# Causal multi-head attention with null keys, linear position bias and residual

A Trainium2 kernel in Tile, and a series of changes to it. Each change is traced through the code, then its result is given.

Python generators called streams trace projection, guard (row maximum), attention and output matmuls, interleaved by the stream whose `due()` is smallest. Each stream step adds a cost to `clock`, and every 800 ns of `clock` one `tick()` steps the flows that are due, in creation order; flows evacuate PSUM on the scalar and vector engines, work on the results there and on gpsimd, normalize `x` and load heads. `x` has `B` = 8 batches. Projected q, k and v, and the attention output, pass through DRAM scratch (`qscr`, `kscr`, `vscr`, `oscr`), written by flows and read back by transposing or plain DMAs. A load is ordered behind a store only if the store was traced first, and `sent` counts the traced stores. Queues named in `PIN` are held to the order of tracing, and each tag's `bufs` slots bound how many of its tiles are live.

## The inputs

The reference program's inputs, by name, type and shape:

~~~text
L0_attn_x: float32 [8, 1024, 512]
L0_attn_norm_g: float32 [512]
L0_attn_norm_b: float32 [512]
L0_attn_Wq: float32 [512, 1024]
L0_attn_Wkv: float32 [512, 2048]
L0_attn_q_scale: float32 [64]
L0_attn_k_scale: float32 [64]
L0_attn_null_kv: float32 [16, 4, 64]
L0_attn_Wout: float32 [1024, 512]
L0_ffn_attn_mask: bool [2048, 2048]
L0_ffn_Wg: float32 [512, 16]
L0_ffn_Wq: float32 [16, 512, 64]
L0_ffn_bq: float32 [16, 64]
L0_ffn_Wkv: float32 [16, 512, 128]
L0_ffn_bkv: float32 [16, 128]
L0_ffn_Wo: float32 [16, 64, 512]
L0_ffn_bo: float32 [512]
L0_ffn_ln_g: float32 [512]
L0_ffn_ln_b: float32 [512]
~~~

## The kernel

This version passes the check below.

~~~python
import collections
import math
import numpy as np
import concourse.bass as bass
import concourse.tile as tile
from concourse import mybir
from concourse._compat import with_exitstack
F32 = mybir.dt.float32
F16 = mybir.dt.float16
BF16 = mybir.dt.bfloat16
AF = mybir.ActivationFunctionType
ALU = mybir.AluOpType
AX = mybir.AxisListType
PSUM = bass.MemoryType.PSUM
DRAM = bass.MemoryType.DRAM
EPS = 1e-5
H = 16
DH = 64
N = 1024
D = 512
NQB = N // 128
NPAIR = H // 2
SX = 256.0
SZ = 8.0
SW = 256.0
SK = 16.0
SV = 16.0
LOGSP = 9.0 * math.log(2.0)
BIG = -1.0e30
NBUF = 4
PB = 4
PFB = 3
OFB = 2
KQB = 4
QNB = 3
SKEW = 3
GLEAD = 2
PLEAD = 5
FLAG = 2
GAP = 2
FBURST = 0.2
SLOT = 0.8
POOL_LO = {(1, 2)}
AUG0 = 111
PIN = ["scalar", "gpsimd"]
def _slopes():
    start = 2.0 ** (-2.0 ** (-(math.log2(H) - 3)))
    return np.array([start * start**i for i in range(H)], dtype=np.float32)
def shape_constants():
    tok = np.arange(N)
    kaug = np.zeros((64, N), np.float32)
    kaugn = np.zeros((64, 2), np.float32)
    qaug = np.zeros((H, 17, N), np.float32)
    s = _slopes() * np.float32(256.0)
    hi = s.astype(np.float16).astype(np.float32)
    lo = s - hi
    for r in range(NQB):
        for half in range(2):
            row = 47 + 2 * r + half
            kaug[row] = (tok - 128 * r) / 16.0
            kaugn[row] = (np.array([-2, -1]) - 128 * r) / 16.0
            qaug[:, row - 47] = np.where(tok[None, :] // 128 == r, (lo if half else hi)[:, None], 0.0)
    kaug[63] = SK
    kaugn[63] = SK
    kaugn = np.tile(kaugn[:, None, :], (1, H, 1)).reshape(64, 2 * H)
    pick = np.zeros((128, NQB), np.float32)
    for row in range(128):
        if (row % 64) < 48:
            pick[row, (row % 16) // 2] = 1.0
    return {
        "kaug": kaug.astype(np.float16),
        "kaugn": kaugn.astype(np.float16),
        "qaug": qaug.astype(np.float16),
        "pick": pick.astype(np.float16),
    }
class _Queue:
    def __init__(self, tc, eng):
        self.tc, self.eng, self.last = tc, eng, None
    def __getattr__(self, name):
        f = getattr(self.eng, name)
        if not callable(f):
            return f
        def call(*a, **k):
            r = f(*a, **k)
            ins = getattr(r, "ins", None)
            if ins is not None:
                if self.last is not None:
                    self.tc.add_manual_dep(
                        ins, self.last,
                        mybir.DependencyInfo(mybir.DependencyClass.NoSync, mybir.DependencyReason.DATA),
                        reason="program order")
                self.last = ins.name
            return r
        return call
class InOrder:
    def __init__(self, tc, names):
        self._nc = tc.nc
        for n in names:
            setattr(self, n, _Queue(tc, getattr(tc.nc, n)))
    def __getattr__(self, name):
        return getattr(self._nc, name)
@with_exitstack
def attention_block(ctx, tc, x, norm_g, norm_b, Wq, Wkv, q_scale, k_scale, null_kv, Wout, ln_g, ln_b,
                    kaug, kaugn, qaug, pick, out):
    nc = InOrder(tc, PIN)
    B = x.shape[0]
    const = ctx.enter_context(tc.tile_pool(name="const", bufs=1))
    pa = ctx.enter_context(tc.tile_pool(name="pa", bufs=2))
    pn = ctx.enter_context(tc.tile_pool(name="pn", bufs=2))
    pp = ctx.enter_context(tc.tile_pool(name="pp", bufs=PB))
    sm = ctx.enter_context(tc.tile_pool(name="sm", bufs=4))
    dr = ctx.enter_context(tc.tile_pool(name="dr", bufs=1, space=DRAM))
    ps_p = ctx.enter_context(tc.tile_pool(name="ps_p", bufs=2, space=PSUM))
    ps_g = ctx.enter_context(tc.tile_pool(name="ps_g", bufs=2, space=PSUM))
    ps_s = ctx.enter_context(tc.tile_pool(name="ps_s", bufs=2, space=PSUM))
    ps_o = ctx.enter_context(tc.tile_pool(name="ps_o", bufs=2, space=PSUM))
    flows = []
    gap = [1]
    sent = collections.Counter()
    class Flow:
        def __init__(self, gen):
            self.gen, self.wait, self.done = gen, 1, False
            flows.append(self)
        def step(self):
            w = next(self.gen, None)
            if w is None:
                self.done = True
                flows.remove(self)
            else:
                self.wait = w
        def finish(self):
            while not self.done:
                self.step()
    def tick():
        for f in list(flows):
            f.wait -= 1
            if f.wait <= 0 and not f.done:
                f.step()
    def cost(n):
        return max(27.0, n / 2.4) + 3.0
    def fl(ap):
        return ap.rearrange("p a b -> p (a b)")
    nc.scalar.preload_act_table_set("natural_log_exp_and_others")
    def rows(ap, width, name):
        t = const.tile([128, width], F32, name=name)
        nc.sync.dma_start(t, ap.unsqueeze(0).to_broadcast([128, width]))
        return t
    gz = rows(norm_g, D, "gz")
    bz = rows(norm_b, D, "bz")
    gl = rows(ln_g, D, "gl")
    bl = rows(ln_b, D, "bl")
    nc.vector.tensor_scalar_mul(gz, gz, SZ)
    nc.vector.tensor_scalar_mul(bz, bz, SZ)
    qks = rows(q_scale, DH, "qks")
    kss = rows(k_scale, DH, "kss")
    nc.vector.tensor_mul(qks, qks, kss)
    nc.vector.tensor_scalar_mul(qks, qks, 8.0)
    ident = const.tile([128, 128], BF16, name="ident")
    nc.gpsimd.memset(ident, 0.0)
    nc.gpsimd.affine_select(out=ident, in_=ident, pattern=[[-1, 128]], compare_op=ALU.not_equal,
                            fill=1.0, base=0, channel_multiplier=1)
    upper = const.tile([128, 128], BF16, name="upper")
    nc.gpsimd.memset(upper, BIG)
    nc.gpsimd.affine_select(out=upper, in_=upper, pattern=[[1, 128]], compare_op=ALU.is_gt,
                            fill=0.0, base=0, channel_multiplier=-1)
    gmask = const.tile([128, N], BF16, name="gmask")
    nc.gpsimd.memset(gmask[:, : N - 128], 0.0)
    nc.gpsimd.tensor_copy(gmask[:, N - 128 :], upper)
    def rsqrt(v, width, gain, tag, box):
        y = sm.tile([128, width], F32, name=tag + "y", tag=tag + "y")
        nc.scalar.activation(y, v, AF.Ln)
        nc.scalar.activation(y, y, AF.Exp, scale=-0.5)
        yield gap[0]
        t = sm.tile([128, width], F32, name=tag + "t", tag=tag + "t")
        nc.gpsimd.tensor_tensor(t, y, y, ALU.mult)
        nc.gpsimd.tensor_tensor(t, t, v, ALU.mult)
        nc.gpsimd.tensor_scalar(t, t, -0.5 * gain, 1.5 * gain, ALU.mult, ALU.add)
        nc.gpsimd.tensor_tensor(y, y, t, ALU.mult)
        box.append(y)
        yield gap[0]
    def weight(rows_, cols, name):
        return tuple(const.tile([128, rows_ // 128, cols], F16, name=name + x) for x in "hl")
    def split_weight(w, pool, src, cols, o, chunks, ahead):
        for c in chunks:
            st = pool.tile([128, 512], F32, name="wst", tag="wst", bufs=7)
            nc.sync.dma_start(st, src[c * 128 : (c + 1) * 128, cols])
            ahead.append((w, c, o, st))
    def split_chunk(w, c, o, st, eng):
        hi, lo = w[0][:, c, o : o + 512], w[1][:, c, o : o + 512]
        nc.scalar.activation(hi, st, AF.Copy, scale=SW)
        eng.scalar_tensor_tensor(lo, st, SW, hi, ALU.mult, ALU.subtract)
    wk, wv, wq = weight(D, 1024, "wk"), weight(D, 1024, "wv"), weight(D, 1024, "wq")
    wo = weight(1024, D, "wo")
    def nulls():
        nkv = null_kv.rearrange("h (n s) d -> s (h n) d", s=2)
        nk = wp.tile([32, DH], F32, name="nk", tag="nk", bufs=2)
        nc.sync.dma_start(nk, nkv[0])
        nsq = wp.tile([32, DH], F32, name="nsq", tag="nsq", bufs=1)
        yield 4
        nc.vector.tensor_mul(nsq, nk, nk)
        nss = sm.tile([128, 1], F32, name="nss", tag="nss")
        nc.vector.memset(nss, 1.0)
        nc.vector.tensor_reduce(nss[:32], nsq, AX.X, ALU.add)
        nc.vector.tensor_scalar_max(nss, nss, 1e-24)
        box = []
        yield from rsqrt(nss, 1, SK, "n", box)
        nrn = box[0]
        nc.vector.tensor_scalar(nk, nk, nrn[:32, 0:1], None, ALU.mult)
        nkf = wp.tile([32, 2, DH], F16, name="nkf", tag="nkf", bufs=1)
        nc.vector.tensor_copy(nkf[:, 0], nk)
        nc.vector.tensor_tensor(nkf[:, 1], nk, nkf[:, 0], ALU.subtract)
        yield 1
        nc.sync.dma_start_transpose(kan.unsqueeze(1), fl(nkf))
        yield 4
        nc.sync.dma_start(kbn[0:64], kan[0:64])
        nc.sync.dma_start(kbn[64:128], kaugn)
        nv = wp.tile([32, DH], F32, name="nv", tag="nk", bufs=2)
        nc.sync.dma_start(nv, nkv[1])
        nvf = wp.tile([32, 2, 65], F16, name="nvf", tag="nvf", bufs=1)
        yield 4
        nc.scalar.activation(nvf[:, 0, 0:64], nv, AF.Copy, scale=SV)
        nc.vector.scalar_tensor_tensor(nvf[:, 1, 0:64], nv, SV, nvf[:, 0, 0:64], ALU.mult, ALU.subtract)
        nc.vector.memset(nvf[:, 0, 64:65], 1.0)
        nc.vector.memset(nvf[:, 1, 64:65], 0.0)
        yield 2
        nvd = dr.tile([32, 2, 65], F16, name="nvd")
        nc.sync.dma_start(nvd, nvf)
        yield 4
        nvs = nvd.rearrange("(p e n) s d -> e s n p d", e=2, n=2)
        nvz = dr.tile([2, 4, NQB, 2, NPAIR, 65], F16, name="nvz")
        zero = wp.tile([16, NPAIR * 65], F16, name="zero", tag="zero", bufs=1)
        nc.vector.memset(zero, 0.0)
        for e in range(2):
            for part, s in ((0, 0), (1, 0), (2, 1)):
                for i in range(2):
                    nc.sync.dma_start(nvz[e, part, :, i], nvs[e, s, i].unsqueeze(0).to_broadcast([NQB, NPAIR, 65]))
            nc.sync.dma_start(nvz[e, 3].rearrange("q n p d -> (q n) (p d)"), zero)
        yield 6
        nvr = wp.tile([128, NPAIR, 65], F16, name="nvr", tag="nvr", bufs=1)
        nc.sync.dma_start(nvr, nvz.rearrange("e s q n p d -> (e s q n) p d"))
        pickt = const.tile([128, NQB], F16, name="pickt")
        nc.sync.dma_start(pickt, pick)
        yield 6
        for pr in range(NPAIR):
            nc.gpsimd.tensor_tensor(vsel[:, pr], nvr[:, pr].unsqueeze(1).to_broadcast([128, NQB, 65]),
                                    pickt.unsqueeze(2).to_broadcast([128, NQB, 65]), ALU.mult)
            yield 2
    kan = const.tile([128, 2 * H], F16, name="kan")
    kbn = const.tile([128, 2 * H], F16, name="kbn")
    vsel = const.tile([128, NPAIR, NQB, 65], F16, name="vsel")
    qscr = [dr.tile([N, H * 128], F16, name=f"qscr{b}") for b in range(B)]
    kscr = [dr.tile([N, H * 128], F16, name=f"kscr{b}") for b in range(B)]
    vscr = [dr.tile([N, H * 129], F16, name=f"vscr{b}") for b in range(B)]
    oscr = [dr.tile([N, NPAIR * 256], F16, name=f"oscr{b}") for b in range(B)]
    base = [dr.tile([N, D], F32, name=f"base{b}") for b in range(B)]
    nts = {}
    def norm_stats(v, tag):
        st = sm.tile([128, nc.vector.BN_STATS_DIM], F32, name=tag + "st", tag=tag + "st")
        nc.vector.bn_stats(st, v)
        mv = sm.tile([128, nc.vector.BN_AGGR_DIM], F32, name=tag + "mv", tag=tag + "mv")
        nc.vector.bn_aggr(mv, st)
        ve = sm.tile([128, 1], F32, name=tag + "ve", tag=tag + "ve")
        nc.vector.tensor_scalar_add(ve, mv[:, 1:2], EPS)
        return mv, ve
    def normalize(T, pl, lag):
        b, tt = divmod(T, NQB)
        rs = slice(tt * 128, (tt + 1) * 128)
        xt = pl.tile([128, D], F32, name="xt", tag="xt")
        nc.sync.dma_start(xt, x[b, rs])
        yield 4
        mv1, ve = norm_stats(xt, "l1")
        yield 1
        r1 = []
        yield from rsqrt(ve, 1, 1.0, "l1", r1)
        xn = pl.tile([128, D], F32, name="xn", tag="xn", bufs=1)
        nc.vector.tensor_scalar(xn, xt, mv1[:, 0:1], r1[0][:, 0:1], ALU.subtract, ALU.mult)
        mv2, ve = norm_stats(xn, "l2")
        yield 1
        nat = pl.tile([128, 4, D], F16, name="nat", tag="nat", bufs=1)
        nc.scalar.activation(nat[:, 0], xn, AF.Copy, scale=SX)
        r2 = []
        yield from rsqrt(ve, 1, 1.0, "l2", r2)
        z = pl.tile([128, D], F32, name="z", tag="z")
        nc.vector.tensor_scalar(z, xn, mv2[:, 0:1], r2[0][:, 0:1], ALU.subtract, ALU.mult)
        nc.vector.scalar_tensor_tensor(nat[:, 1], xn, SX, nat[:, 0], ALU.mult, ALU.subtract)
        yield lag
        zg = pl.tile([128, D], F32, name="zg", tag="zg", bufs=1)
        nc.gpsimd.tensor_tensor(zg, z, gz, ALU.mult)
        yield lag
        nc.gpsimd.tensor_tensor(zg, zg, bz, ALU.add)
        yield lag
        nc.scalar.copy(nat[:, 2], zg)
        yield 1
        nc.vector.tensor_tensor(nat[:, 3], zg, nat[:, 2], ALU.subtract)
        yield 1
        nt = pl.tile([128, 16, 128], F16, name="nt", tag="nt")
        nc.sync.dma_start_transpose(nt, fl(nat))
        nts[T] = nt
        yield 1
        nc.gpsimd.tensor_tensor(z, z, gl, ALU.mult)
        yield lag
        nc.gpsimd.tensor_tensor(z, z, bl, ALU.add)
        yield lag
        nc.gpsimd.tensor_tensor(z, z, xt, ALU.add)
        yield 2
        nc.sync.dma_start(base[b][rs], z)
    def normed(p, floor, gain, tag, box):
        qn = pn.tile([128, 8, DH], F32, name="qn", tag="qn", bufs=QNB)
        nc.scalar.copy(fl(qn), p)
        sq = pn.tile([128, 8, DH], F32, name="sq", tag="sq", bufs=1)
        nc.scalar.activation(sq, qn, AF.Square)
        yield gap[0]
        ss = sm.tile([128, 8], F32, name=tag + "ss", tag=tag + "ss")
        nc.vector.tensor_reduce(ss, sq, AX.X, ALU.add)
        nc.vector.tensor_scalar_max(ss, ss, floor)
        yield gap[0]
        rn = []
        yield from rsqrt(ss, 8, gain, tag, rn)
        nc.vector.tensor_tensor(qn, qn, rn[0].unsqueeze(2).to_broadcast([128, 8, DH]), ALU.mult)
        box.append(qn)
        yield gap[0]
    def evac_k(p, b, rs, half):
        box = []
        yield from normed(p, (1e-12 * SX * SW) ** 2, SK, "k", box)
        ko = pn.tile([128, 8, 128], F16, name="ko", tag="kqv", bufs=KQB)
        nc.scalar.copy(ko[:, :, 0:64], box[0])
        yield gap[0]
        nc.gpsimd.tensor_tensor(ko[:, :, 64:128], box[0], ko[:, :, 0:64], ALU.subtract)
        yield gap[0] + 1
        sent["kq", b] += 1
        nc.sync.dma_start(kscr[b][rs, half * 1024 : half * 1024 + 1024], fl(ko))
    def evac_q(p, b, rs, half):
        box = []
        yield from normed(p, (1e-12 * SZ * SW) ** 2, 1.0, "q", box)
        qn = box[0]
        nc.gpsimd.tensor_tensor(qn, qn, qks.unsqueeze(1).to_broadcast([128, 8, DH]), ALU.mult)
        yield gap[0] + 1
        qo = pn.tile([128, 8, 128], F16, name="qo", tag="kqv", bufs=KQB)
        nc.scalar.copy(qo[:, :, 64:128], qn)
        yield gap[0]
        nc.gpsimd.tensor_tensor(qo[:, :, 0:64], qn, qo[:, :, 64:128], ALU.subtract)
        yield gap[0] + 1
        sent["kq", b] += 1
        nc.sync.dma_start(qscr[b][rs, half * 1024 : half * 1024 + 1024], fl(qo))
    def evac_v(p, b, rs, half):
        vo = pn.tile([128, 8, 129], F16, name="vo", tag="kqv", bufs=KQB)
        pv = p.rearrange("p (h d) -> p h d", d=DH)
        nc.scalar.activation(vo[:, :, 64:128], pv, AF.Copy, scale=SV / (SX * SW))
        nc.gpsimd.memset(vo[:, :, 128:129], 1.0)
        yield gap[0]
        nc.vector.scalar_tensor_tensor(vo[:, :, 0:64], pv, SV / (SX * SW), vo[:, :, 64:128], ALU.mult, ALU.subtract)
        yield gap[0]
        sent["v", b] += 1
        nc.sync.dma_start(vscr[b][rs, half * 8 * 129 : (half + 1) * 8 * 129], fl(vo))
    def project(T):
        b, tt = divmod(T, NQB)
        rs = slice(tt * 128, (tt + 1) * 128)
        nt = nts.pop(T)
        for half in range(2):
            cols = slice(half * 512, half * 512 + 512)
            for w, first, evac in ((wk, 0, evac_k), (wv, 0, evac_v), (wq, 8, evac_q)):
                weights_ready(w, half)
                p = ps_p.tile([128, 512], F32, name="pj", tag="pj")
                for c in range(4):
                    hi, lo = nt[:, first + c], nt[:, first + 4 + c]
                    nc.tensor.matmul(p, hi, w[0][:, c, cols], start=(c == 0), stop=False)
                    yield cost(512)
                    nc.tensor.matmul(p, hi, w[1][:, c, cols], start=False, stop=False)
                    yield cost(512)
                    nc.tensor.matmul(p, lo, w[0][:, c, cols], start=False, stop=(c == 3))
                    if c == 3:
                        Flow(evac(p, b, rs, half))
                    yield cost(512)
    vts, ofs, states, tTs = {}, {}, {}, {}
    attended = [-1]
    def load_head(n):
        b, h = divmod(n, H)
        while attended[0] < n - NBUF or sent["kq", b] < 4 * NQB:
            yield 1
        pr, e = divmod(h, 2)
        cols = slice(h * 128, h * 128 + 128)
        qc = pk.tile([128, N], F16, name="qc", tag="qc")
        nc.sync.dma_start_transpose(qc.unsqueeze(1), qscr[b][:, cols])
        ka = pk.tile([128, N], F16, name="ka", tag="ka")
        nc.sync.dma_start_transpose(ka.unsqueeze(1), kscr[b][:, cols])
        qg, kb = qgs[n % NBUF], kbs[n % NBUF]
        nc.sync.dma_start(qg[AUG0:128], qaug[h])
        yield 3
        nc.sync.dma_start(qg[0:64], qc[64:128])
        nc.sync.dma_start(kb[0:64], ka[0:64])
        states[n] = (ka, kb, qc, qg)
    def load_values(i):
        b, pr = divmod(i, NPAIR)
        while sent["v", b] < 2 * NQB:
            tick()
        vt = pk.tile([128, NQB, 258], F16, name="vt", tag="vt", bufs=2)
        nc.sync.dma_start(vt, vscr[b][:, pr * 258 : (pr + 1) * 258].rearrange("(k p) c -> p k c", p=128))
        vts[i] = vt
    def guard(n):
        b, h = divmod(n, H)
        pr, e = divmod(h, 2)
        ka, kb, qc, qg = states[n]
        sn = ps_g.tile([128, NQB, 2], F32, name="sn", tag="g")
        for qb in range(NQB):
            q = slice(qb * 128, (qb + 1) * 128)
            nc.tensor.matmul(sn[:, qb], qg[:, q], kbn[:, 2 * h : 2 * h + 2], start=True, stop=False)
            nc.tensor.matmul(sn[:, qb], qc[:, q], kan[:, 2 * h : 2 * h + 2], start=False, stop=True)
            if qb % 4 == 3:
                yield 8 * cost(2)
        snf = sm.tile([128, NQB, 2], F32, name="snf", tag="snf")
        m0 = sm.tile([128, NQB], F32, name="m0", tag="m0")
        m1 = sm.tile([128, NQB], F32, name="m1", tag="m1")
        mx = sm.tile([128, NQB], F32, name="mx", tag="mx")
        def null_max():
            nc.vector.tensor_copy(fl(snf), fl(sn))
            nc.vector.tensor_reduce(m0, snf, AX.X, ALU.max)
            yield 1
        Flow(null_max())
        def reduce(g, w, mo, prev, acc):
            junk = pp.tile([128, 512], BF16, name="junk", tag="junk", bufs=1)
            nc.vector.tensor_tensor_reduce(junk[:, :w], g[:, :w], gmask[:, mo : mo + w], 1.0, prev,
                                           ALU.add, ALU.max, acc)
            yield 1
        for qb in range(NQB):
            q = slice(qb * 128, (qb + 1) * 128)
            prev = m0[:, qb : qb + 1]
            end = 128 * (qb + 1)
            for c0 in range(0, end, 512):
                w = min(512, end - c0)
                g = ps_g.tile([128, 512], F32, name="g", tag="g")
                nc.tensor.matmul(g[:, :w], qg[:, q], kb[:, c0 : c0 + w], start=True, stop=True)
                acc = (mx if c0 + w == end else m1)[:, qb : qb + 1]
                last = Flow(reduce(g, w, N - end + c0, prev, acc))
                prev = acc
                yield cost(w)
        def shift():
            last.finish()
            rt = sm.tile([128, 16, NQB], F16, name="rt", tag="rt", bufs=2)
            nc.vector.tensor_scalar(rt, mx.unsqueeze(1).to_broadcast([128, 16, NQB]), -1.0 / SK, LOGSP,
                                    ALU.mult, ALU.add)
            tn = sm.tile([128, NQB, 2], F32, name="tn", tag="tn", bufs=2)
            nc.vector.scalar_tensor_tensor(tn, rt[:, 0].unsqueeze(2).to_broadcast([128, NQB, 2]), SK, snf,
                                           ALU.mult, ALU.add)
            yield 1
            rT = sm.tile([128, 128], F16, name="rT", tag="rT", bufs=2)
            nc.sync.dma_start_transpose(rT.unsqueeze(1), fl(rt))
            nc.scalar.activation(tn, tn, AF.Exp, scale=1.0 / SK)
            yield 1
            tf = sm.tile([128, 8, 2 * NQB], F16, name="tf", tag="tf", bufs=2)
            tv = fl(tn)
            nc.vector.tensor_copy(tf, tv.unsqueeze(1).to_broadcast([128, 8, 2 * NQB]))
            nc.vector.tensor_tensor(tf[:, 4 * e], tv, tf[:, 4 * e + 1], ALU.subtract)
            yield 2
            nc.sync.dma_start(qg[127:128, :], rT[0:NQB])
            tT = sm.tile([128, 128], F16, name="tT", tag="tT", bufs=4)
            nc.sync.dma_start_transpose(tT.unsqueeze(1), fl(tf))
            tTs[n] = tT
        Flow(shift())
    def attention():
        pend = []
        def weights_of(sc, w, ph, pf, pl, pool):
            nc.scalar.activation(ph[:, :w], sc[:, :w], AF.Exp, scale=1.0 / SK)
            nc.scalar.activation(pf[:, :w], sc[:, :w], AF.Exp, scale=1.0 / SK)
            yield 1
            (nc.gpsimd if pool else nc.vector).tensor_tensor(pl[:, :w], pf[:, :w], ph[:, :w], ALU.subtract)
            yield 1
        def ready(o, of, b, pr, e, s):
            rd = sm.tile([128, 4], F32, name="rd", tag="rd")
            nc.vector.reciprocal(rd, o[:, :, 64])
            on = pn.tile([128, 4, DH], F32, name="on", tag="on")
            nc.vector.tensor_tensor(on, o[:, :, 0:64], rd.unsqueeze(2).to_broadcast([128, 4, DH]), ALU.mult)
            yield gap[0]
            oh = of[:, 4 * s : 4 * s + 4, 0, e]
            nc.scalar.copy(oh, on)
            yield gap[0]
            nc.gpsimd.tensor_tensor(of[:, 4 * s : 4 * s + 4, 1, e], on, oh, ALU.subtract)
            if e == 1 and s == 1:
                yield 2
                dst = oscr[b][:, pr * 256 : (pr + 1) * 256]
                sent["o", b] += 1
                nc.sync.dma_start(dst.rearrange("(q p) c -> p q c", p=128), of.rearrange("p q s e d -> p q (s e d)"))
        def values():
            flow, o, of, n, s, kk, ph, pl, vt = pend.pop(0)
            flow.finish()
            b, h = divmod(n, H)
            pr, e = divmod(h, 2)
            v0 = e * 129
            t = max(0, kk - 4 * s)
            last = kk == 4 * s + 3
            for qb in range(t, 4):
                c = slice(128 * (qb - t), 128 * (qb - t) + 128)
                nc.tensor.matmul(o[:, qb, 0:65], ph[:, c], vt[:, kk, v0 + 64 : v0 + 129], start=False, stop=False)
                nc.tensor.matmul(o[:, qb, 0:64], ph[:, c], vt[:, kk, v0 : v0 + 64], start=False, stop=False)
                nc.tensor.matmul(o[:, qb, 0:65], pl[:, c], vt[:, kk, v0 + 64 : v0 + 129], start=False,
                                 stop=last and qb == 3)
                yield 3 * cost(65)
            if last:
                Flow(ready(o, of, b, pr, e, s))
        for n in range(NS):
            b, h = divmod(n, H)
            pr, e = divmod(h, 2)
            while n not in tTs:
                yield None
            ka, kb, qc, qg = states.pop(n)
            vt = vts[n // 2]
            tT = tTs.pop(n)
            nr = slice(64 * e, 64 * e + 64)
            if e == 0:
                ofs[b, pr] = pn.tile([128, NQB, 2, 2, DH], F16, name="of", tag="of", bufs=OFB)
            of = ofs[b, pr]
            for s in range(2):
                o = ps_o.tile([128, 4, 65], F32, name="o", tag="o")
                nc.tensor.matmul(fl(o), tT[nr], vsel[nr, pr, 4 * s : 4 * s + 4].rearrange("p q d -> p (q d)"),
                                 start=True, stop=False)
                yield cost(260)
                for kk in range(4 * s + 4):
                    t = max(0, kk - 4 * s)
                    w = 512 - 128 * t
                    q = slice(512 * s + 128 * t, 512 * s + 512)
                    k = slice(128 * kk, 128 * kk + 128)
                    sc = ps_s.tile([128, 512], F32, name="sc", tag="sc")
                    diag = kk >= 4 * s
                    nc.tensor.matmul(sc[:, :w], kb[:, k], qg[:, q], start=True, stop=False)
                    nc.tensor.matmul(sc[:, :w], ka[:, k], qc[:, q], start=False, stop=not diag)
                    if diag:
                        nc.tensor.matmul(sc[:, :128], upper, ident, start=False, stop=True)
                    ph = pp.tile([128, 512], F16, name="ph", tag="ph")
                    pf = pp.tile([128, 512], F32, name="pf", tag="pf", bufs=PFB)
                    pl = pp.tile([128, 512], F16, name="pl", tag="pl")
                    fw = Flow(weights_of(sc, w, ph, pf, pl, (s, kk) in POOL_LO))
                    pend.append((fw, o, of, n, s, kk, ph, pl, vt))
                    yield 2 * cost(w) + diag * cost(128)
                    if len(pend) > SKEW:
                        yield from values()
                    if e == 0 and s == 0 and kk == 3 and n + 2 < NS:
                        load_values(n // 2 + 1)
            attended[0] = n
        while pend:
            yield from values()
    ots = {}
    def fetch(T):
        b, tt = divmod(T, NQB)
        rs = slice(tt * 128, (tt + 1) * 128)
        ot = pa.tile([128, 16, 128], F16, name="ot", tag="ot")
        nc.sync.dma_start_transpose(ot, oscr[b][rs])
        bs = pa.tile([128, D], F32, name="bs", tag="bs")
        nc.sync.dma_start(bs, base[b][rs])
        ots[T] = ot, bs
    def finish(T):
        b, tt = divmod(T, NQB)
        rs = slice(tt * 128, (tt + 1) * 128)
        while sent["o", b] < NPAIR:
            yield None
        if T not in ots:
            fetch(T)
        ot, bs = ots.pop(T)
        p = ps_p.tile([128, 512], F32, name="pj", tag="pj")
        for c in range(NPAIR):
            nc.tensor.matmul(p, ot[:, 2 * c], wo[0][:, c], start=(c == 0), stop=False)
            nc.tensor.matmul(p, ot[:, 2 * c], wo[1][:, c], start=False, stop=False)
            yield 2 * cost(512)
            nc.tensor.matmul(p, ot[:, 2 * c + 1], wo[0][:, c], start=False, stop=(c == NPAIR - 1))
            if c == 3 and T + 1 < NT and (T + 1) % NQB:
                fetch(T + 1)
            if c == NPAIR - 1:
                Flow(store(p, bs, b, rs))
            yield cost(512)
    def store(p, bs, b, rs):
        nc.vector.scalar_tensor_tensor(bs, p, 1.0 / (SV * SW), bs, ALU.mult, ALU.add)
        yield 1
        nc.sync.dma_start(out[b, rs], bs)
    NT, NS = B * NQB, B * H
    ahead = []
    split_done = set()
    def split_next():
        w, c, o, st = ahead.pop(0)
        split_chunk(w, c, o, st, nc.vector)
        split_done.add((id(w), c, o))
    def weights_ready(w, half):
        while (id(w), 3, half * 512) not in split_done:
            while len(split_plan) and len(ahead) < 6:
                split_plan.pop(0)()
            split_next()
            tick()
    split_plan = []
    wst = tc.tile_pool(name="wst", bufs=2)
    wp = wst.__enter__()
    for half in range(2):
        for w, src, c0 in ((wk, Wkv, 0), (wv, Wkv, 1024), (wq, Wq, 0)):
            for c in range(4):
                split_plan.append(lambda w=w, src=src, c0=c0, c=c, half=half: split_weight(
                    w, wp, src, slice(c0 + half * 512, c0 + half * 512 + 512), half * 512, [c], ahead))
    for c in range(8):
        split_plan.append(lambda c=c: split_weight(wo, wp, Wout, slice(0, 512), 0, [c], ahead))
    def pool_of(T):
        return wp if T < NQB and T % 2 else pa
    norms = {T: Flow(normalize(T, pool_of(T), 1)) for T in range(min(2, NT))}
    OVER = object()
    class Stream:
        def __init__(self, gen, count, total, per, at, burst=1.0):
            self.gen, self.count, self.total, self.per, self.at, self.burst = gen, count, total, per, at, burst
            self.i, self.spent, self.cur = 0, 0.0, None
        def due(self):
            return self.at + self.per * (self.i + self.burst * min(1.0, self.spent / self.total))
        def step(self):
            if self.cur is None:
                self.cur = self.gen(self.i)
            c = next(self.cur, OVER)
            if c is OVER:
                self.cur, self.spent, self.i = None, 0.0, self.i + 1
                return 0.0
            self.spent += c or 0.0
            return c
        def over(self):
            return self.i >= self.count
    def projection(T):
        while T not in nts:
            tick()
        if T + 1 < NT and T + 1 not in norms:
            norms[T + 1] = Flow(normalize(T + 1, pool_of(T + 1), 1 if T < NQB else 2))
        if T < NQB and T + 2 < NT and T + 2 <= NQB and T + 2 not in norms:
            norms[T + 2] = Flow(normalize(T + 2, pool_of(T + 2), 1))
        return project(T)
    loaded = set()
    def guarded(n):
        for m in (n, n + 1):
            if m < NS and m not in loaded:
                loaded.add(m)
                Flow(load_head(m))
        while n not in states:
            yield None
        if n == 0:
            load_values(0)
        yield from guard(n)
    per_attn = 2 * 4608 / 2.4 + 24 * 3 + 8 * cost(128) + 2 * cost(260) + 36 * 3 * cost(65)
    per_guard = 4608 / 2.4 + 12 * 3 + 16 * cost(2)
    s_proj = Stream(projection, NT, 72 * cost(512), 2.0, -16.0 - PLEAD)
    s_guard = Stream(guarded, NS, per_guard, 1.0, -GLEAD)
    s_attn = Stream(lambda i: attention(), 1, per_attn * NS, float(NS), 0.0)
    s_out = Stream(finish, NT, 24 * cost(512), 2.0, 16.0 + FLAG, FBURST)
    for _ in range(4):
        split_plan.pop(0)()
    fnull = Flow(nulls())
    clock, nxt = 0.0, SLOT * 1e3
    pk = None
    streams = [s_attn, s_guard, s_proj, s_out]
    while streams:
        cur = min(streams, key=lambda z: z.due())
        if pk is None and cur is s_guard:
            while split_plan or ahead:
                if split_plan:
                    split_plan.pop(0)()
                split_next()
            fnull.finish()
            gap[0] = GAP
            wst.__exit__(None, None, None)
            pk = ctx.enter_context(tc.tile_pool(name="pk", bufs=NBUF))
            kbs = [pk.tile([128, N], F16, name=f"kb{i}", bufs=1) for i in range(NBUF)]
            qgs = [pk.tile([128, N], F16, name=f"qg{i}", bufs=1) for i in range(NBUF)]
            for i in range(NBUF):
                nc.sync.dma_start(kbs[i][64:128], kaug)
                nc.gpsimd.memset(qgs[i][64:128], 0.0)
        c = cur.step()
        if c is None:
            rest = [z for z in streams if z is not cur]
            cur = min(rest, key=lambda z: z.due()) if rest else cur
            c = cur.step()
            if c is None:
                tick()
                c = 0.0
        clock += c
        while clock >= nxt:
            tick()
            nxt += SLOT * 1e3
            if pk is None and split_plan:
                split_plan.pop(0)()
            if pk is None and ahead:
                split_next()
        streams = [z for z in streams if not z.over()]
    while flows:
        tick()
_INS = {
    "x": "L0_attn_x", "norm_g": "L0_attn_norm_g", "norm_b": "L0_attn_norm_b", "Wq": "L0_attn_Wq",
    "Wkv": "L0_attn_Wkv", "q_scale": "L0_attn_q_scale", "k_scale": "L0_attn_k_scale",
    "null_kv": "L0_attn_null_kv", "Wout": "L0_attn_Wout", "ln_g": "L0_ffn_ln_g", "ln_b": "L0_ffn_ln_b",
}
def kernel(**inputs):
    import concourse.bacc as _bacc
    from concourse.bass_utils import run_bass_kernel_spmd as _run
    nc = _bacc.Bacc("TRN2", target_bir_lowering=False, num_devices=1)
    arrays, args = {}, {}
    given = {k: np.ascontiguousarray(inputs[v]) for k, v in _INS.items()}
    given.update(shape_constants())
    for name, a in given.items():
        arrays[f"in_{name}_dram"] = a
        args[name] = nc.dram_tensor(f"in_{name}_dram", a.shape, mybir.dt.from_np(a.dtype), kind="ExternalInput").ap()
    out = nc.dram_tensor("out_0_dram", given["x"].shape, F32, kind="ExternalOutput").ap()
    with tile.TileContext(nc) as tc:
        attention_block(tc, out=out, **args)
    r = _run(nc, [arrays], core_ids=[0])
    return r.results[0]["out_0_dram"]
~~~

## The check

Each version is built for the chip and then run in the instruction-level simulator with its race detector on. The run must end, and the outputs must be finite and agree with the reference within bounds. A version can fail by a data race (a PSUM bank conflict among them), a semaphore race, a deadlock, NaN or inf, wrong values, a read of memory that it has not written, or a refusal by the build. The simulator fills memory that was never written with NaN and refuses most reads of bytes that still belong to an earlier tile. Tile gives a tile its slot at its first write; tiles of one tag take their slots in the order in which the code first writes them, while other ready work may be reordered; a deadlock over slots is found when the kernel is built.

## Change 1, to the kernel above

~~~diff
--- before.py
+++ after.py
@@ -33,16 +33,16 @@
 OFB = 2
 KQB = 4
 QNB = 3
-SKEW = 3
+SKEW = 2
 GLEAD = 2
 PLEAD = 5
 FLAG = 2
 GAP = 2
 FBURST = 0.2
 SLOT = 0.8
-POOL_LO = {(1, 2)}
+POOL_LO = {(0, 1), (1, 1), (1, 4)}
 AUG0 = 111
-PIN = ["scalar", "gpsimd"]
+PIN = ["tensor", "scalar", "vector", "gpsimd"]
 def _slopes():
     start = 2.0 ** (-2.0 ** (-(math.log2(H) - 3)))
     return np.array([start * start**i for i in range(H)], dtype=np.float32)
@@ -605,11 +605,11 @@
         def step(self):
             if self.cur is None:
                 self.cur = self.gen(self.i)
-            c = next(self.cur, OVER)
-            if c is OVER:
+            c = next(self.cur, None)
+            if c is None:
                 self.cur, self.spent, self.i = None, 0.0, self.i + 1
                 return 0.0
-            self.spent += c or 0.0
+            self.spent += c
             return c
         def over(self):
             return self.i >= self.count
@@ -626,12 +626,13 @@
         for m in (n, n + 1):
             if m < NS and m not in loaded:
                 loaded.add(m)
-                Flow(load_head(m))
+                f = Flow(load_head(m))
+                if m == n:
+                    f.finish()
+                    load_values(0)
         while n not in states:
-            yield None
-        if n == 0:
-            load_values(0)
-        yield from guard(n)
+            tick()
+        return guard(n)
     per_attn = 2 * 4608 / 2.4 + 24 * 3 + 8 * cost(128) + 2 * cost(260) + 36 * 3 * cost(65)
     per_guard = 4608 / 2.4 + 12 * 3 + 16 * cost(2)
     s_proj = Stream(projection, NT, 72 * cost(512), 2.0, -16.0 - PLEAD)
@@ -660,15 +661,7 @@
             for i in range(NBUF):
                 nc.sync.dma_start(kbs[i][64:128], kaug)
                 nc.gpsimd.memset(qgs[i][64:128], 0.0)
-        c = cur.step()
-        if c is None:
-            rest = [z for z in streams if z is not cur]
-            cur = min(rest, key=lambda z: z.due()) if rest else cur
-            c = cur.step()
-            if c is None:
-                tick()
-                c = 0.0
-        clock += c
+        clock += cur.step()
         while clock >= nxt:
             tick()
             nxt += SLOT * 1e3
~~~

The change makes `Stream.step` take `None` as the end of an item, finishes `load_head(0)` inside `guarded`, pins `tensor` and `vector` order, lowers `SKEW` and widens `POOL_LO`. Two things are to be checked: whether `sent["kq", 0]` is complete when `f.finish()` steps `load_head` alone, and whether `attention` and `finish` find `tTs` and `sent["o", b]` ready, so that neither yields `None` early.

Batch 0 makes 32 k and q stores, and its last `evac_q` starts with the last matmul of tile 7. `guarded(0)` is due at −2, halfway through tile 9, so 109 costs of 216 ns lie between: 29 ticks. With `gap[0]` still 1 that flow needs 11. `sent["kq", 0]` is therefore 32 and `f.finish()` leaves the loop at once.

`shift` fills `tTs` on its fifth tick, and at least 11 pass before `attention` asks, so `attention` yields no `None`. For batch 7 the last `ready` starts when `attention` ends, at clock 2,597,027; `s_attn` wins the tie at due 128, so T=55 is still whole. Its 5,192 ns contain six multiples of 800. With `gap[0]` at 2, `ready` counts `sent["o", 7]` on tick 1+2+2+2 = 7.

`finish(56)` therefore tests 7 against `NPAIR` = 8 and yields `None`. `step` ends the item and returns 0.0, so `clock` stands still, no tick follows, and tiles 57 to 63 end the same way. The final `while flows` loop stores `oscr[7]`, but all 1024 rows of `out[7]` stay unwritten.

Verdict: it produces NaN or inf.

Result: the version produced NaN or inf.

~~~text
output 0 (8, 1024, 512): relative error nan (under 2e-2 is asked for); farthest at (7, 0, 0): nan for 3.2739040851593018; 524288 of 4194304 elements are not finite
~~~

## Change 2, to the kernel above

~~~diff
--- before.py
+++ after.py
@@ -33,16 +33,16 @@
 OFB = 2
 KQB = 4
 QNB = 3
-SKEW = 3
+SKEW = 2
 GLEAD = 2
 PLEAD = 5
 FLAG = 2
 GAP = 2
 FBURST = 0.2
 SLOT = 0.8
-POOL_LO = {(1, 2)}
+POOL_LO = {(0, 1), (1, 1), (1, 4)}
 AUG0 = 111
-PIN = ["scalar", "gpsimd"]
+PIN = ["tensor", "scalar", "vector", "gpsimd"]
 def _slopes():
     start = 2.0 ** (-2.0 ** (-(math.log2(H) - 3)))
     return np.array([start * start**i for i in range(H)], dtype=np.float32)
@@ -595,7 +595,6 @@
     def pool_of(T):
         return wp if T < NQB and T % 2 else pa
     norms = {T: Flow(normalize(T, pool_of(T), 1)) for T in range(min(2, NT))}
-    OVER = object()
     class Stream:
         def __init__(self, gen, count, total, per, at, burst=1.0):
             self.gen, self.count, self.total, self.per, self.at, self.burst = gen, count, total, per, at, burst
@@ -605,11 +604,11 @@
         def step(self):
             if self.cur is None:
                 self.cur = self.gen(self.i)
-            c = next(self.cur, OVER)
-            if c is OVER:
+            c = next(self.cur, None)
+            if c is None:
                 self.cur, self.spent, self.i = None, 0.0, self.i + 1
                 return 0.0
-            self.spent += c or 0.0
+            self.spent += c
             return c
         def over(self):
             return self.i >= self.count
@@ -626,12 +625,13 @@
         for m in (n, n + 1):
             if m < NS and m not in loaded:
                 loaded.add(m)
-                Flow(load_head(m))
+                f = Flow(load_head(m))
+                if m == n:
+                    f.finish()
+                    load_values(0)
         while n not in states:
-            yield None
-        if n == 0:
-            load_values(0)
-        yield from guard(n)
+            tick()
+        return guard(n)
     per_attn = 2 * 4608 / 2.4 + 24 * 3 + 8 * cost(128) + 2 * cost(260) + 36 * 3 * cost(65)
     per_guard = 4608 / 2.4 + 12 * 3 + 16 * cost(2)
     s_proj = Stream(projection, NT, 72 * cost(512), 2.0, -16.0 - PLEAD)
@@ -652,7 +652,6 @@
                     split_plan.pop(0)()
                 split_next()
             fnull.finish()
-            gap[0] = GAP
             wst.__exit__(None, None, None)
             pk = ctx.enter_context(tc.tile_pool(name="pk", bufs=NBUF))
             kbs = [pk.tile([128, N], F16, name=f"kb{i}", bufs=1) for i in range(NBUF)]
@@ -660,15 +659,7 @@
             for i in range(NBUF):
                 nc.sync.dma_start(kbs[i][64:128], kaug)
                 nc.gpsimd.memset(qgs[i][64:128], 0.0)
-        c = cur.step()
-        if c is None:
-            rest = [z for z in streams if z is not cur]
-            cur = min(rest, key=lambda z: z.due()) if rest else cur
-            c = cur.step()
-            if c is None:
-                tick()
-                c = 0.0
-        clock += c
+        clock += cur.step()
         while clock >= nxt:
             tick()
             nxt += SLOT * 1e3
~~~

The change lets `None` end a stream item, finishes `load_head(0)` inside `guarded`, leaves `gap[0]` at 1, pins `tensor` and `vector` order, lowers `SKEW` and widens `POOL_LO`. Two things are to be checked: whether `sent["o", b]` reaches `NPAIR` before `finish` first tests it for each batch, and whether `sent["kq", 0]` is complete when `f.finish()` steps `load_head` alone.

For batches 0 to 6 the last `ready` flow starts about 0.13 head into the next batch, and `finish` first tests at due 16b+18. The 1.87 heads between cost at least 19,000 ns of attention and guard work, 23 ticks. With `gap[0]` at 1, `ready` waits 1+1+1+2 = 5 ticks before it counts.

Batch 7 is the tight one. `attention` ends at clock 2,597,027, where T=55 is due 128 but loses the tie to `s_attn`. T=55 then adds 24 × 216.33 = 5,192 ns and passes six multiples of 800. Five ticks fit, so `sent["o", 7]` is 8 and `finish(56)` yields no `None`.

The last `evac_q` of tile 7 starts 109 matmul costs before `guarded(0)`, which gives 29 ticks. It needs 1 + 5 + 2 + 1 + 2 = 11, so all 32 increments, each directly before its store, are traced and `f.finish()` meets a false loop condition. `shift` likewise fills `tTs` in 5 of at least 11 ticks, so `attention` never ends early and every output tile is written.

Nor do the pinned queues close a cycle. `finish` gives up its `pj` just after due 18.4+2T, before the q group at 18.67+2T needs a slot. `evac_v` last reads its `pj` on tick 1+1 = 2, and 13 costs of 216 ns, three ticks, pass before that slot is claimed again. Every other PSUM tile is read in its flow's first step, and `values` of block k−4 is traced before block k claims its `ph` and `pl`.

Verdict: it passes the check.

Result: the version passed the check.

## Change 3, on top of change 2

~~~diff
--- before.py
+++ after.py
@@ -595,6 +595,7 @@
     def pool_of(T):
         return wp if T < NQB and T % 2 else pa
     norms = {T: Flow(normalize(T, pool_of(T), 1)) for T in range(min(2, NT))}
+    OVER = object()
     class Stream:
         def __init__(self, gen, count, total, per, at, burst=1.0):
             self.gen, self.count, self.total, self.per, self.at, self.burst = gen, count, total, per, at, burst
@@ -637,7 +638,7 @@
     s_proj = Stream(projection, NT, 72 * cost(512), 2.0, -16.0 - PLEAD)
     s_guard = Stream(guarded, NS, per_guard, 1.0, -GLEAD)
     s_attn = Stream(lambda i: attention(), 1, per_attn * NS, float(NS), 0.0)
-    s_out = Stream(finish, NT, 24 * cost(512), 2.0, 16.0 + FLAG, FBURST)
+    s_out = Stream(finish, NT, 24 * cost(512), 2.0, 16.0 + FLAG)
     for _ in range(4):
         split_plan.pop(0)()
     fnull = Flow(nulls())
~~~

The change drops `FBURST` from `s_out`, so its due time advances fully with the work spent, and defines an `OVER` object that nothing uses. Two things are to be checked: whether `sent["o", b]` has reached `NPAIR` whenever `finish` starts a batch's first tile, and whether the new interleaving on the pinned `tensor` queue lets the slots of `pj`, `ot` and `bs` be released in order.

With `gap[0]` at 1, `ready` counts on its fifth tick. Batches 0 to 6 allow at least 23 ticks before the first test, and for batch 7 T=55's 5,192 ns give six, so `sent["o", b]` is complete.

`finish(1)` now spans due 20 to 22 and keeps one of two `pj` slots through projection 21's first v group. That group's last matmul is traced at clock 569,146; the next tick is at 569,600. The first q matmul and `guard(23)`'s first `qb` 6 block are both due 21⅔, but `s_proj` doubles a rounded-down 21⅓ while `s_guard` rounds 23⅔ up. Hence q is traced at 569,363 and `g` at 569,579. The tick then traces `evac_v`'s activation and `reduce` of `g`; `evac_v`'s `scalar_tensor_tensor` comes one tick later.

The q matmul waits for v's slot, since `finish(1)`'s remaining matmuls are behind it. v's slot waits for `scalar_tensor_tensor`, pinned behind `reduce` on `vector`. `reduce` waits for `g`, pinned behind the q matmul on `tensor`. The circle is closed.

Verdict: it deadlocks.

Result: the version deadlocked.

~~~text
DeadlockException: Deadlock detected!
Tile vt_12833 (needed by I-12834, InstDMACopy from kernel.py::397) is waiting for a slot of tag 'vt' (without tag= or offset=, a tile's tag is its name) of pool 'pk' (bufs=2); all of that tag's slots are held by vt_11003, vt_11915.
Tile ot_13087 (needed by I-13088, InstDmaTransposeAnt from kernel.py::545) is waiting for a slot of tag 'ot' (without tag= or offset=, a tile's tag is its name) of pool 'pa' (bufs=2); all of that tag's slots are held by ot_11253, ot_12168.
Tile bs_13089 (needed by I-13090, InstDMACopy from kernel.py::547) is waiting for a slot of tag 'bs' (without tag= or offset=, a tile's tag is its name) of pool 'pa' (bufs=2); all of that tag's slots are held by bs_11255, bs_12170.
[cut]
~~~

## Change 4, to the kernel above

~~~diff
--- before.py
+++ after.py
@@ -33,16 +33,16 @@
 OFB = 2
 KQB = 4
 QNB = 3
-SKEW = 3
+SKEW = 2
 GLEAD = 2
 PLEAD = 5
 FLAG = 2
 GAP = 2
 FBURST = 0.2
 SLOT = 0.8
-POOL_LO = {(1, 2)}
+POOL_LO = {(0, 1), (1, 1), (1, 4)}
 AUG0 = 111
-PIN = ["scalar", "gpsimd"]
+PIN = ["tensor", "scalar", "vector", "gpsimd"]
 def _slopes():
     start = 2.0 ** (-2.0 ** (-(math.log2(H) - 3)))
     return np.array([start * start**i for i in range(H)], dtype=np.float32)
@@ -374,9 +374,9 @@
     vts, ofs, states, tTs = {}, {}, {}, {}
     attended = [-1]
     def load_head(n):
+        while attended[0] < n - NBUF:
+            yield 1
         b, h = divmod(n, H)
-        while attended[0] < n - NBUF or sent["kq", b] < 4 * NQB:
-            yield 1
         pr, e = divmod(h, 2)
         cols = slice(h * 128, h * 128 + 128)
         qc = pk.tile([128, N], F16, name="qc", tag="qc")
@@ -391,8 +391,6 @@
         states[n] = (ka, kb, qc, qg)
     def load_values(i):
         b, pr = divmod(i, NPAIR)
-        while sent["v", b] < 2 * NQB:
-            tick()
         vt = pk.tile([128, NQB, 258], F16, name="vt", tag="vt", bufs=2)
         nc.sync.dma_start(vt, vscr[b][:, pr * 258 : (pr + 1) * 258].rearrange("(k p) c -> p k c", p=128))
         vts[i] = vt
~~~

The change removes the `sent` tests from `load_head` and `load_values`, lowers `SKEW` to 2, moves more `pl` subtractions to `gpsimd`, and pins `tensor` and `vector` order. Two things are to be checked: whether the pinned queues and tile slots form no cycle, and whether all stores of a batch into `kscr`, `qscr` and `vscr` are traced before the loads that read them.

Queue and data edges point back in trace order, so a cycle needs a slot claimed before its last reader is traced. `sc`, `g`, `o` and the k and q `pj` are read only in a flow's first step; flows step in creation order, so nothing ahead of that step needs a later matmul. Only `evac_v` reads PSUM later, 1+2 = 3 ticks in. Its slot is next needed 13 costs of 216 ns later, 2,812 ns, which is three ticks. `finish` keeps its `pj` only from due 18+2T to 18.4+2T, before the next q group at 18.67+2T. For `ph` and `pl`, `values` of block k−4 is traced before block k.

`guarded(0)` comes 109 matmul costs, 29 ticks, after tile 7's last `evac_q` starts, which needs 11. `load_head(16b)` starts at due 16b−3, the projection having ended at 16b−5: at least 20,540 ns, 25 ticks, against 19 at `gap[0]` 2. `load_values` runs later still, and `evac_v` needs 5 ticks. Every store is traced before its load.

Verdict: it passes the check.

Result: the version passed the check.

## Change 5, on top of change 4

~~~diff
--- before.py
+++ after.py
@@ -262,7 +262,7 @@
         ve = sm.tile([128, 1], F32, name=tag + "ve", tag=tag + "ve")
         nc.vector.tensor_scalar_add(ve, mv[:, 1:2], EPS)
         return mv, ve
-    def normalize(T, pl, lag):
+    def normalize(T, pl, gap):
         b, tt = divmod(T, NQB)
         rs = slice(tt * 128, (tt + 1) * 128)
         xt = pl.tile([128, D], F32, name="xt", tag="xt")
@@ -283,12 +283,12 @@
         z = pl.tile([128, D], F32, name="z", tag="z")
         nc.vector.tensor_scalar(z, xn, mv2[:, 0:1], r2[0][:, 0:1], ALU.subtract, ALU.mult)
         nc.vector.scalar_tensor_tensor(nat[:, 1], xn, SX, nat[:, 0], ALU.mult, ALU.subtract)
-        yield lag
+        yield gap
         zg = pl.tile([128, D], F32, name="zg", tag="zg", bufs=1)
         nc.gpsimd.tensor_tensor(zg, z, gz, ALU.mult)
-        yield lag
+        yield gap
         nc.gpsimd.tensor_tensor(zg, zg, bz, ALU.add)
-        yield lag
+        yield gap
         nc.scalar.copy(nat[:, 2], zg)
         yield 1
         nc.vector.tensor_tensor(nat[:, 3], zg, nat[:, 2], ALU.subtract)
@@ -298,9 +298,9 @@
         nts[T] = nt
         yield 1
         nc.gpsimd.tensor_tensor(z, z, gl, ALU.mult)
-        yield lag
+        yield gap
         nc.gpsimd.tensor_tensor(z, z, bl, ALU.add)
-        yield lag
+        yield gap
         nc.gpsimd.tensor_tensor(z, z, xt, ALU.add)
         yield 2
         nc.sync.dma_start(base[b][rs], z)
@@ -309,7 +309,7 @@
         nc.scalar.copy(fl(qn), p)
         sq = pn.tile([128, 8, DH], F32, name="sq", tag="sq", bufs=1)
         nc.scalar.activation(sq, qn, AF.Square)
-        yield gap[0]
+        yield GAP
         ss = sm.tile([128, 8], F32, name=tag + "ss", tag=tag + "ss")
         nc.vector.tensor_reduce(ss, sq, AX.X, ALU.add)
         nc.vector.tensor_scalar_max(ss, ss, floor)
@@ -374,9 +374,9 @@
     vts, ofs, states, tTs = {}, {}, {}, {}
     attended = [-1]
     def load_head(n):
-        while attended[0] < n - NBUF:
+        b, h = divmod(n, H)
+        while attended[0] < n - NBUF or sent["kq", b] < 4 * NQB:
             yield 1
-        b, h = divmod(n, H)
         pr, e = divmod(h, 2)
         cols = slice(h * 128, h * 128 + 128)
         qc = pk.tile([128, N], F16, name="qc", tag="qc")
@@ -391,6 +391,8 @@
         states[n] = (ka, kb, qc, qg)
     def load_values(i):
         b, pr = divmod(i, NPAIR)
+        while sent["v", b] < 2 * NQB:
+            tick()
         vt = pk.tile([128, NQB, 258], F16, name="vt", tag="vt", bufs=2)
         nc.sync.dma_start(vt, vscr[b][:, pr * 258 : (pr + 1) * 258].rearrange("(k p) c -> p k c", p=128))
         vts[i] = vt
~~~

The change renames `normalize`'s parameter `lag` to `gap`, makes the first wait in `normed` the constant `GAP`, and restores the `sent` tests in `load_head` and `load_values`. Two things are to be checked: whether `rsqrt`, called from `normalize`, still reads the outer `gap` list, and whether the longer wait lets the single `sq` slot be released without a cycle through the pinned queues.

`rsqrt` is defined in `attention_block`, so its `gap[0]` is looked up in that enclosing scope, where `gap = [1]` is bound. The parameter of `normalize` is local to `normalize`, whose body yields `gap` only as the number 1 or 2 passed to it; `yield from rsqrt(...)` does not change where `rsqrt` finds its names. Both waits keep their values.

`sq` is written by `nc.scalar.activation` in the first step of `normed` and read by `nc.vector.tensor_reduce` after `GAP` = 2 ticks. The closest next writer is the k group after a q group, 12 matmuls or 2,596 ns away, which holds three ticks. The reader is traced first, so the slot wait points back in trace order, as the pinned queue edges do. `p` is still copied before the wait, so `pj` is released no later. Once `gap[0]` is 2 the constant changes nothing.

Before that, `evac_q` takes 12 ticks instead of 11, and 29 pass before `guarded(0)`, so the restored tests find 32 and 16 stores counted.

Verdict: it passes the check.

Result: the version passed the check.

## Change 6, on top of change 4

~~~diff
--- before.py
+++ after.py
@@ -374,9 +374,9 @@
     vts, ofs, states, tTs = {}, {}, {}, {}
     attended = [-1]
     def load_head(n):
-        while attended[0] < n - NBUF:
+        b, h = divmod(n, H)
+        while attended[0] < n - NBUF or sent["kq", b] < 4 * NQB:
             yield 1
-        b, h = divmod(n, H)
         pr, e = divmod(h, 2)
         cols = slice(h * 128, h * 128 + 128)
         qc = pk.tile([128, N], F16, name="qc", tag="qc")
@@ -391,6 +391,8 @@
         states[n] = (ka, kb, qc, qg)
     def load_values(i):
         b, pr = divmod(i, NPAIR)
+        while sent["v", b] < 2 * NQB:
+            tick()
         vt = pk.tile([128, NQB, 258], F16, name="vt", tag="vt", bufs=2)
         nc.sync.dma_start(vt, vscr[b][:, pr * 258 : (pr + 1) * 258].rearrange("(k p) c -> p k c", p=128))
         vts[i] = vt
~~~

The change restores the `sent` tests, so `load_head` yields until `sent["kq", b]` is complete and `load_values` ticks until `sent["v", b]` is complete. Two things are to be checked: whether the `tick()` loop in `load_values` can end on flows already started, without stepping `s_proj`, and whether `load_head` reads `kscr` and `qscr` only after all their stores for that batch are traced.

Batch b makes 2 × 8 = 16 `evac_v` flows, equal to `2 * NQB`, and the last starts near due 16b−5.33. `load_values(8b)` is called from head 16b−2, near due 16b−1.74, and `load_values(0)` from `guarded(0)` with `s_proj` at least halfway through tile 9. All 16 flows exist by then, so ticks alone could finish them. Each needs at most 1+2+2 = 5 ticks, and more than 25 have passed, so the loop makes no trip. Other calls for the batch come later.

Four k and q stores for each of 8 tiles give 32 = `4 * NQB`. Each `sent["kq", b] += 1` stands directly before its `dma_start` with no `yield` between, so a passed test means all 32 stores are traced and both transposes are ordered behind them. The `yield 1` sits in a flow, so `s_proj` is free to run meanwhile. `load_head(16b)` starts at least 25 ticks after the last `evac_q`, which needs 19, and `load_head(0)` has 29 against 11. The test therefore holds nothing back, and slots are claimed in the same order as in the version it starts from.

Verdict: it passes the check.

Result: the version passed the check.
